# A change to a kernel

A Trainium2 kernel in raw Bass. Each change is traced through the code before it is run; then its result is given, and at the end why.

## The inputs

From the reference program:

~~~python
kernel_name = 'mk_macaron_d1_jaxref_r8_368061'
_drawn_inputs = setup_inputs
def setup_inputs(seed: int=0):
    np.random.seed(seed)
    _w = jnp.asarray
    def _L0_attn_setup():
        import jax, jax.numpy as jnp
        import numpy as np
        B, T, D = (8, 512, 128)
        def log_g(x):
            return jnp.where(x >= 0, jnp.log(jnp.maximum(x, 0) + 0.5), -jax.nn.softplus(-x))
        key = jax.random.key(seed)
        kx, kf, ki, kh = jax.random.split(key, 4)
        s = 1.0 / np.sqrt(D).astype(np.float32)
        return {'x': jax.random.normal(kx, (B, T, D), dtype=jnp.float32), 'Wf': jax.random.normal(kf, (D, D), dtype=jnp.float32) * s, 'Wi': jax.random.normal(ki, (D, D), dtype=jnp.float32) * s, 'Wh': jax.random.normal(kh, (D, D), dtype=jnp.float32) * s}
    _L0_attn_in = _L0_attn_setup()
    def _L0_ffn_setup():
        import jax, jax.numpy as jnp
        import numpy as np
        EPS = 1e-08
        def _ternary_linear(x, w):
            alpha = jnp.mean(jnp.abs(w))
            w_t = jnp.sign(w) * (jnp.abs(w) > 0.5 * alpha).astype(w.dtype)
            w_q = w + jax.lax.stop_gradient(w_t - w)
            d = x.shape[-1]
            rms = jnp.sqrt(jnp.sum(x * x, axis=-1, keepdims=True)) / jnp.sqrt(jnp.asarray(d, x.dtype))
            x_norm = x / (rms + EPS)
            return jnp.einsum('bsd,fd->bsf', x_norm, w_q)
        key = jax.random.key(seed)
        k1, k2, k3 = jax.random.split(key, 3)
        d_model, d_ff = (128, 512)
        B, S = (4, 512)
        x = jax.random.normal(k1, (B, S, d_model), dtype=jnp.float32)
        w_up = jax.random.normal(k2, (d_ff, d_model), dtype=jnp.float32) * 0.02
        w_down = jax.random.normal(k3, (d_model, d_ff), dtype=jnp.float32) * 0.02
        return {'x': x, 'w_up': w_up, 'w_down': w_down}
    _L0_ffn_in = _L0_ffn_setup()
    _d = {'L0_attn_x': _L0_attn_in['x'], 'L0_attn_Wf': _L0_attn_in['Wf'], 'L0_attn_Wi': _L0_attn_in['Wi'], 'L0_attn_Wh': _L0_attn_in['Wh'], 'L0_ffn_w_up': _L0_ffn_in['w_up'], 'L0_ffn_w_down': _L0_ffn_in['w_down']}
    _x0 = _d['L0_attn_x']
    _d['L0_attn_x'] = jax.random.normal(jax.random.fold_in(jax.random.key(seed), 1), (32, 256, 128), dtype=_x0.dtype)
    del _x0
    return _d
def setup_inputs(seed=0):
    import zlib
    import numpy as np
    out = dict(_drawn_inputs(seed))
    spreads = {}
    factors = {}
    for name, (base, spread) in spreads.items():
        noise = np.random.default_rng([zlib.crc32(name.encode()), seed]).standard_normal(out[name].shape)
        drawn = base * np.exp(spread * noise) if base else spread * noise
        out[name] = jnp.asarray(drawn.astype(out[name].dtype))
    for name, factor in factors.items():
        out[name] = (out[name] * factor).astype(out[name].dtype)
    return out
~~~

## The kernel

This version passes the check below.

~~~python
from contextlib import ExitStack
import concourse.bass as bass
from concourse import mybir
F32 = mybir.dt.float32
F16 = mybir.dt.float16
BF16 = mybir.dt.bfloat16
ALU = mybir.AluOpType
ACT = mybir.ActivationFunctionType
AXIS = mybir.AxisListType
P = 128
TILES = 4
GT = TILES * P
LN_EPS = 1e-5
RMS_EPS = 1e-8
H_SPLIT = 256.0
XN_SPLIT = 4096.0
POOL_TILES = 2
OFF_DIAGONAL = -float(2 ** 60)
def build_macaron(nc, x_in, w_f, w_i, w_h, w_up, w_down, x_out):
    batch, seq, d = x_in.shape
    dff = w_up.shape[0]
    chunks = dff // P
    tiles = batch * seq // P
    groups = tiles // TILES
    assert d == P and chunks == 4 and GT % seq == 0 and groups % 2 == 0
    x_src = x_in.rearrange("b s d -> (b s) d").rearrange("(n p) d -> p n d", p=P)
    x_dst = x_out.rearrange("b s d -> (b s) d").rearrange("(n p) d -> p n d", p=P)
    with ExitStack() as ctx:
        def sb(name, shape, dt=F32):
            return ctx.enter_context(nc.sbuf_tensor(name, shape, dt))
        def sem(name):
            return ctx.enter_context(nc.semaphore(name))
        X = sb("X", [P, tiles, d])
        ident = sb("ident", [P, P])
        ident16 = sb("ident16", [P, P], BF16)
        off_diag = sb("off_diag", [P, TILES, P], BF16)
        ones = sb("ones", [P, P])
        half = sb("half", [P, 4 * TILES])
        minus_half = sb("minus_half", [P, TILES])
        up_raw = sb("up_raw", [P, chunks, d])
        down_raw = sb("down_raw", [P, dff])
        gate_raw = sb("gate_raw", [P, 3, d])
        below = sb("below", [P, dff])
        up_t = sb("up_t", [P, dff])
        down_t = sb("down_t", [P, dff])
        abs_sum = sb("abs_sum", [P, 2])
        limit = sb("limit", [P, 4])
        up_w = sb("up_w", [P, dff], F16)
        down_w = sb("down_w", [P, chunks, d], F16)
        gate_w = sb("gate_w", [P, 3, d])
        st = sb("st", [P, 3, 2, TILES, 6])
        mv = [sb(f"mv{l}", [P, tiles, 2]) for l in range(3)]
        neg_mean = [sb(f"neg_mean{l}", [P, tiles]) for l in range(3)]
        shift = sb("shift", [P, tiles])
        rstd = [sb(f"rstd{l}", [P, tiles]) for l in range(3)]
        var_eps = [sb(f"var_eps{l}", [P, 2, 4 * TILES]) for l in range(3)]
        root = [sb(f"root{l}", [P, 2, 4 * TILES]) for l in range(3)]
        den = [sb(f"den{l}", [P, 2, 2 * TILES]) for l in range(3)]
        xn = sb("xn", [P, 2, TILES, d])
        xt_hi = sb("xt_hi", [P, 2, GT], F16)
        xt_lo = sb("xt_lo", [P, 2, GT], F16)
        h_hi = sb("h_hi", [P, 2, chunks, GT], F16)
        h_lo = sb("h_lo", [P, 2, chunks, GT], F16)
        h_half = sb("h_half", [P, 2, chunks, GT], F16)
        square_junk = sb("square_junk", [P, 2, TILES, P], BF16)
        ssq = sb("ssq", [P, 2, TILES])
        rms = sb("rms", [P, 2, TILES])
        rms_den = sb("rms_den", [P, 2, TILES])
        y_scale = sb("y_scale", [P, 2, TILES])
        xt = sb("xt", [P, 2, GT])
        sig_h = sb("sig_h", [P, 2, GT])
        sig_i = sb("sig_i", [P, 2, GT])
        cand = sb("cand", [P, 2, GT])
        inject = sb("inject", [P, 2, GT])
        hidden = sb("hidden", [P, 2, GT])
        T = ctx.enter_context(nc.psum_tensor("T", [P, GT], F32))
        G = ctx.enter_context(nc.psum_tensor("G", [P, TILES, P], F32))
        U01 = ctx.enter_context(nc.psum_tensor("U01", [P, 2, GT], F32))
        U23 = ctx.enter_context(nc.psum_tensor("U23", [P, 2, GT], F32))
        Y = ctx.enter_context(nc.psum_tensor("Y", [P, 2, TILES, d], F32))
        U = [U01, U23]
        Z = [[U01[:, 0, :], U01[:, 1, :], U23[:, 0, :]],
             [U23[:, 1, :], Y[:, 0].rearrange("p t d -> p (t d)"), Y[:, 1].rearrange("p t d -> p (t d)")]]
        O = G
        x_loaded = [sem(f"x_loaded{g}") for g in range(groups)]
        x_stored = sem("x_stored")
        w_up_loaded, w_down_loaded, w_gate_loaded = sem("w_up_loaded"), sem("w_down_loaded"), sem("w_gate_loaded")
        consts_set, ident_zero = sem("consts_set"), sem("ident_zero")
        wsum_done, wtotal_done, limit_done = sem("wsum_done"), sem("wtotal_done"), sem("limit_done")
        below_done, ternary_done = sem("below_done"), sem("ternary_done")
        w_turned, w_taken = sem("w_turned"), sem("w_taken")
        stats_done = [sem(f"stats_done{l}") for l in range(3)]
        mv_done = [sem(f"mv_done{l}") for l in range(3)]
        var_set = [sem(f"var_set{l}") for l in range(3)]
        root_done = [sem(f"root_done{l}") for l in range(3)]
        den_done = [sem(f"den_done{l}") for l in range(3)]
        rstd_done = [sem(f"rstd_done{l}") for l in range(3)]
        shift_done, xn_act_ready = sem("shift_done"), sem("xn_act_ready")
        xn_ready, xt_ready, xt_taken, hi_ready = sem("xn_ready"), sem("xt_ready"), sem("xt_taken"), sem("hi_ready")
        up_ready, gelu_done = sem("up_ready"), sem("gelu_done")
        h_hi_done, h_lo_done, h_half_done = sem("h_hi_done"), sem("h_lo_done"), sem("h_half_done")
        gram_done, ssq_done, rms_ready = sem("gram_done"), sem("ssq_done"), sem("rms_ready")
        rms_den_done, y_scale_done = sem("rms_den_done"), sem("y_scale_done")
        down_done, ffn_added = sem("down_done"), sem("ffn_added")
        gate_ready, sig_done, cand_done = sem("gate_ready"), sem("sig_done"), sem("cand_done")
        inject_done, scan_done = sem("inject_done"), sem("scan_done")
        turned_back, rnn_added = sem("turned_back"), sem("rnn_added")
        block = ctx.enter_context(nc.Block())
        def cols(g, n=TILES):
            return slice(g * TILES, g * TILES + n)
        def links(l):
            return [(l, g, 1) for g in range(groups if l == 1 else 4)] + \
                   [(l, g, 2) for g in range(groups if l == 1 else 4, groups, 2)]
        def link_of(l, g):
            return next(i for i, (_, first, n) in enumerate(links(l)) if first <= g < first + n)
        def by_both(n):
            return groups + 2 <= n < 2 * groups
        def of_ffn(F):
            return F % groups
        @block.sync
        def _(sp):
            for g in range(groups):
                if g == 2:
                    sp.wait_ge(w_up_loaded, 16)
                    sp.wait_ge(w_down_loaded, 16)
                sp.dma_start(X[:, cols(g), :], x_src[:, cols(g), :]).then_inc(x_loaded[g], 16)
            for g in range(groups):
                sp.wait_ge(ffn_added, groups + g + 1)
                sp.dma_start(x_dst[:, cols(g), :], X[:, cols(g), :]).then_inc(x_stored, 16)
            sp.wait_ge(x_stored, 16 * groups)
        @block.gpsimd
        def _(pool):
            eng = nc.gpsimd
            eng.memset(ident[:], 0.0).then_inc(ident_zero, 1)
            eng.memset(ones[:], 1.0).then_inc(consts_set, 1)
            eng.memset(half[:], 0.5).then_inc(consts_set, 1)
            eng.memset(minus_half[:], -0.5).then_inc(consts_set, 1)
            pool.wait_ge(ident_zero, 1)
            eng.affine_select(out=ident[:], in_=ident[:], compare_op=ALU.not_equal, fill=1.0, base=0,
                              pattern=[[-1, P]], channel_multiplier=1).then_inc(consts_set, 1)
            def gram_constants():
                eng.memset(ident16[:], 0.0).then_inc(ident_zero, 1)
                eng.memset(off_diag[:], OFF_DIAGONAL).then_inc(ident_zero, 1)
                pool.wait_ge(ident_zero, 3)
                eng.affine_select(out=ident16[:], in_=ident16[:], compare_op=ALU.not_equal, fill=1.0, base=0,
                                  pattern=[[-1, P]], channel_multiplier=1).then_inc(consts_set, 1)
                eng.affine_select(out=off_diag[:], in_=off_diag[:], compare_op=ALU.not_equal, fill=0.0, base=0,
                                  pattern=[[0, TILES], [-1, P]], channel_multiplier=1).then_inc(consts_set, 1)
            def ln_roots(i, l, first, n):
                w, par, s = n * TILES, i % 2, XN_SPLIT ** -2
                var = mv[l][:, cols(first, w), 1]
                pool.wait_ge(mv_done[l], i + 1)
                eng.tensor_scalar(var_eps[l][:, par, 0:w], var, s * RMS_EPS ** 2, LN_EPS * s * RMS_EPS ** 2,
                                  ALU.mult, ALU.add).then_inc(var_set[l], 1)
                eng.tensor_scalar(var_eps[l][:, par, w:2 * w], var, s, 1.0, ALU.mult, ALU.mult).then_inc(var_set[l], 1)
                eng.tensor_scalar(neg_mean[l][:, cols(first, w)], mv[l][:, cols(first, w), 0], -1.0, 1.0,
                                  ALU.mult, ALU.mult).then_inc(var_set[l], 1)
                pool.wait_ge(var_set[l], 3 * (i + 1))
                eng.tensor_tensor(root[l][:, par, 0:2 * w], var_eps[l][:, par, 0:2 * w], half[:, 0:2 * w],
                                  ALU.pow).then_inc(root_done[l], 1)
                pool.wait_ge(root_done[l], i + 1)
                eng.tensor_tensor(den[l][:, par, 0:w], root[l][:, par, 0:w], root[l][:, par, w:2 * w],
                                  ALU.add).then_inc(den_done[l], 1)
            def rnn_scales(g):
                pool.wait_ge(var_set[1], 2 * (g + 1))
                eng.tensor_tensor(rstd[1][:, cols(g)], var_eps[1][:, g % 2, 0:TILES], minus_half[:],
                                  ALU.pow).then_inc(rstd_done[1], 1)
                pool.wait_ge(rstd_done[1], g + 1)
                eng.tensor_tensor(shift[:, cols(g)], neg_mean[1][:, cols(g)], rstd[1][:, cols(g)],
                                  ALU.mult).then_inc(shift_done, 1)
            def norm(n):
                l, g = divmod(n, groups)
                pool.wait_ge(rstd_done[l], link_of(l, g) + 1)
                if n >= 2:
                    pool.wait_ge(xt_ready, n - 1)
                for t in range(POOL_TILES if by_both(n) else TILES):
                    c = g * TILES + t
                    m = eng.tensor_scalar(xn[:, n % 2, t, :], X[:, c, :], neg_mean[l][:, c:c + 1], rstd[l][:, c:c + 1],
                                          ALU.add, ALU.mult)
                m.then_inc(xn_ready, 1)
            def rms_step(F):
                par = F % 2
                pool.wait_ge(ssq_done, F + 1)
                eng.tensor_tensor(rms[:, par, :], ssq[:, par, :], half[:, 0:TILES], ALU.pow).then_inc(rms_ready, 1)
                pool.wait_ge(rms_ready, F + 1)
                eng.tensor_scalar(rms_den[:, par, :], rms[:, par, :], 2.0 * (2.0 / dff) ** 0.5, 2.0 * H_SPLIT * RMS_EPS,
                                  ALU.mult, ALU.add).then_inc(rms_den_done, 1)
            def inject_step(g):
                pool.wait_ge(cand_done, g + 1)
                pool.wait_ge(sig_done, 3 * g + 2)
                if g >= 2:
                    pool.wait_ge(scan_done, g - 1)
                eng.tensor_tensor(inject[:, g % 2, :], sig_i[:, g % 2, :], cand[:, g % 2, :], ALU.mult).then_inc(inject_done, 1)
            gram_constants()
            ln_roots(0, *links(0)[0])
            norm(0)
            ln_roots(1, *links(0)[1])
            norm(1)
            ln_roots(2, *links(0)[2])
            for s in range(0, 3 * groups):
                k, r, q = s, s - groups, s - 2 * groups
                if s + 2 < 3 * groups:
                    norm(s + 2)
                if 0 <= r < groups:
                    inject_step(r)
                if 0 <= s - 13 < groups:
                    rnn_scales(s - 13)
                if k == 0:
                    ln_roots(3, *links(0)[3])
                if k + 4 < groups and k % 2 == 1:
                    ln_roots(link_of(0, k + 3), *links(0)[link_of(0, k + 3)])
                if 0 <= s - 28 < groups and (s < 32 or s % 2 == 0):
                    ln_roots(link_of(2, s - 28), *links(2)[link_of(2, s - 28)])
                if 0 <= k - 1 < groups:
                    rms_step(k - 1)
                if 0 <= q - 1 < groups:
                    rms_step(q - 1 + groups)
            rms_step(2 * groups - 1)
        @block.scalar
        def _(act):
            eng = nc.scalar
            eng.dma_start(up_raw[:], w_up.rearrange("(c p) d -> p c d", p=P)).then_inc(w_up_loaded, 16)
            eng.dma_start(down_raw[:], w_down).then_inc(w_down_loaded, 16)
            for n, w in enumerate((w_h, w_i, w_f)):
                eng.dma_start(gate_raw[:, n, :], w).then_inc(w_gate_loaded, 16)
            act.preload_act_table(ACT.Gelu)
            def high_part(F):
                n = F if F < groups else F + groups
                act.wait_ge(xt_ready, n + 1)
                if F >= 2:
                    act.wait_ge(up_ready, 2 * F - 2)
                eng.copy(xt_hi[:, F % 2, :], T[:]).then_inc(hi_ready, 1)
            def rnn_moments(g):
                act.wait_ge(mv_done[1], g + 1)
                if g >= 2:
                    act.wait_ge(rstd_done[1], g - 1)
                eng.activation(var_eps[1][:, g % 2, 0:TILES], mv[1][:, cols(g), 1], ACT.Copy, bias=LN_EPS).then_inc(var_set[1], 1)
                eng.mul(neg_mean[1][:, cols(g)], mv[1][:, cols(g), 0], -1.0).then_inc(var_set[1], 1)
            def norm_rest(n):
                g = n - groups
                act.wait_ge(shift_done, g + 1)
                act.wait_ge(xt_ready, n - 1)
                for t in range(POOL_TILES, TILES):
                    c = g * TILES + t
                    m = eng.activation(xn[:, n % 2, t, :], X[:, c, :], ACT.Identity, bias=shift[:, c:c + 1],
                                       scale=rstd[1][:, c:c + 1])
                m.then_inc(xn_act_ready, 1)
            def gelu(F, part):
                act.wait_ge(up_ready, 2 * F + part + 1)
                eng.activation(U[part][:], U[part][:], ACT.Gelu, scale=1.0 / XN_SPLIT).then_inc(gelu_done, 1)
            def h_high(F, part):
                act.wait_ge(gelu_done, 2 * F + part + 1)
                if F >= 2:
                    act.wait_ge(down_done, F - 1)
                eng.mul(h_hi[:, F % 2, 2 * part:2 * part + 2, :], U[part][:], H_SPLIT).then_inc(h_hi_done, 1)
            def copy_turned(g):
                act.wait_ge(xt_ready, groups + g + 1)
                if g >= 2:
                    act.wait_ge(gate_ready, 3 * (g - 1))
                eng.copy(xt[:, g % 2, :], T[:]).then_inc(xt_taken, 1)
            def gate(g, n):
                act.wait_ge(gate_ready, 3 * g + n + 1)
                if n == 1 and g >= 2:
                    act.wait_ge(inject_done, g - 1)
                out = (sig_h[:, g % 2, :], sig_i[:, g % 2, :], Z[g % 2][2])[n]
                eng.activation(out, Z[g % 2][n], ACT.Sigmoid).then_inc(sig_done, 1)
            def turned(n):
                if groups <= n < 2 * groups:
                    copy_turned(n - groups)
                elif n < 3 * groups:
                    high_part(n if n < groups else n - groups)
            def sum_squares(F):
                act.wait_ge(gram_done, F + 1)
                if F >= 2:
                    act.wait_ge(rms_ready, F - 1)
                for t in range(TILES):
                    m = eng.activation(square_junk[:, F % 2, t, :], G[:, t, :], ACT.Relu, accum_out=ssq[:, F % 2, t:t + 1])
                m.then_inc(ssq_done, 1)
            def ffn(F, n_next):
                gelu(F, 0)
                turned(n_next)
                h_high(F, 0)
                gelu(F, 1)
                h_high(F, 1)
                if F not in (0, groups):
                    sum_squares(F - 1)
            act.wait_ge(w_turned, 1)
            eng.copy(up_w[:], Y[:, 0].rearrange("p t d -> p (t d)")).then_inc(w_taken, 1)
            high_part(0)
            act.wait_ge(w_turned, 2)
            eng.copy(gate_w[:], G[:, 0:3, :]).then_inc(w_taken, 1)
            for k in range(groups):
                if k == 1:
                    act.wait_ge(w_turned, 3)
                    eng.copy(down_w[:], Y[:, 1]).then_inc(w_taken, 1)
                ffn(k, k + 1)
                if k >= 12:
                    rnn_moments(k - 12)
            act.preload_act_table(ACT.Sigmoid)
            for r in range(groups):
                if r + 1 < groups:
                    turned(groups + r + 1)
                for n in range(3):
                    gate(r, n)
                if r == 0:
                    sum_squares(groups - 1)
                if by_both(groups + r + 2):
                    norm_rest(groups + r + 2)
                if r + 4 < groups:
                    rnn_moments(r + 4)
            act.preload_act_table(ACT.Gelu)
            turned(2 * groups)
            for k in range(groups):
                ffn(groups + k, 2 * groups + k + 1)
            sum_squares(2 * groups - 1)
        @block.tensor
        def _(pe):
            pe.wait_ge(consts_set, 4)
            pe.wait_ge(wsum_done, 2)
            pe.matmul(G[:, 0, 0:2], ones[:], abs_sum[:], start=True, stop=True).then_inc(wtotal_done, 1)
            pe.wait_ge(ternary_done, 1)
            for c in range(chunks):
                m = pe.transpose(Y[:, 0, c, :], up_t[:, c * P:(c + 1) * P], ident[:])
            m.then_inc(w_turned, 1)
            def turn(n):
                pe.wait_ge(xn_ready, n + 1)
                if by_both(n):
                    pe.wait_ge(xn_act_ready, n - groups - 1)
                if n >= 1:
                    pe.wait_ge(xt_taken, n)
                for t in range(TILES):
                    m = pe.transpose(T[:, t * P:(t + 1) * P], xn[:, n % 2, t, :], ident[:])
                m.then_inc(xt_ready, 1)
            def up(F, part):
                n = F if F < groups else F + groups
                if part == 0:
                    pe.wait_ge(xt_taken, n + 1)
                if F == 0:
                    pe.wait_ge(w_taken, 1)
                elif F == groups:
                    pe.wait_ge(sig_done, 3 * groups - 4 + 2 * part)
                    pe.wait_ge(cand_done, groups - 1 + part)
                    pe.wait_ge(scan_done, groups - 1)
                else:
                    pe.wait_ge(h_lo_done, 2 * F + part - 1)
                for c in range(2):
                    f0 = (2 * part + c) * P
                    pe.matmul(U[part][:, c, :], up_w[:, f0:f0 + P], xt_hi[:, F % 2, :], start=True, stop=False)
                    m = pe.matmul(U[part][:, c, :], up_w[:, f0:f0 + P], xt_lo[:, F % 2, :], start=False, stop=True)
                m.then_inc(up_ready, 1)
            def gram(F):
                par = F % 2
                pe.wait_ge(h_lo_done, 2 * F + 2)
                pe.wait_ge(h_half_done, 2 * F + 2)
                if F == 0:
                    pe.wait_ge(consts_set, 6)
                    pe.wait_ge(w_taken, 2)
                elif F == groups:
                    pe.wait_ge(rnn_added, groups)
                if F >= 1:
                    pe.wait_ge(ssq_done, F)
                pe.matmul(G[:].rearrange("p t d -> p (t d)"), ident16[:], off_diag[:].rearrange("p t d -> p (t d)"),
                          start=True, stop=False)
                for t in range(TILES):
                    for c in range(chunks):
                        hi, half_, lo = (part[:, par, c, t * P:(t + 1) * P] for part in (h_hi, h_half, h_lo))
                        pe.matmul(G[:, t, :], hi, half_, start=False, stop=False)
                        m = pe.matmul(G[:, t, :], hi, lo, start=False, stop=(t == TILES - 1 and c == chunks - 1))
                m.then_inc(gram_done, 1)
            def down(F):
                par = F % 2
                if F == 0:
                    pe.wait_ge(w_taken, 3)
                if F >= 2:
                    pe.wait_ge(ffn_added, F - 1)
                for t in range(TILES):
                    for c in range(chunks):
                        for part in (h_hi, h_lo):
                            m = pe.matmul(Y[:, par, t, :], part[:, par, c, t * P:(t + 1) * P], down_w[:, c, :],
                                          start=(c == 0 and part is h_hi), stop=(c == chunks - 1 and part is h_lo))
                m.then_inc(down_done, 1)
            def gates(g):
                pe.wait_ge(xt_taken, groups + g + 1)
                if g >= 2:
                    pe.wait_ge(cand_done, g - 1)
                    pe.wait_ge(sig_done, 3 * (g - 1))
                    pe.wait_ge(scan_done, g - 1)
                elif g == 0:
                    pe.wait_ge(h_lo_done, 2 * groups)
                for n in range(3):
                    if g == 1 and n >= 1:
                        pe.wait_ge(ffn_added, groups - 2 + n)
                    pe.matmul(Z[g % 2][n], gate_w[:, n, :], xt[:, g % 2, :], start=True, stop=True).then_inc(gate_ready, 1)
            def turn_back(g):
                pe.wait_ge(scan_done, g + 1)
                if g == 0:
                    pe.wait_ge(ssq_done, groups)
                else:
                    pe.wait_ge(rnn_added, g)
                for t in range(TILES):
                    m = pe.transpose(O[:, t, :], hidden[:, g % 2, t * P:(t + 1) * P], ident[:])
                m.then_inc(turned_back, 1)
            turn(0)
            pe.wait_ge(w_gate_loaded, 48)
            pe.wait_ge(limit_done, 1)
            for n in range(3):
                m = pe.transpose(G[:, n, :], gate_raw[:, n, :], ident[:])
            m.then_inc(w_turned, 1)
            up(0, 0)
            turn(1)
            up(0, 1)
            pe.wait_ge(ternary_done, 2)
            for c in range(chunks):
                m = pe.transpose(Y[:, 1, c, :], down_t[:, c * P:(c + 1) * P], ident[:])
            m.then_inc(w_turned, 1)
            for k in range(1, groups):
                up(k, 0)
                turn(k + 1)
                up(k, 1)
                gram(k - 1)
                down(k - 1)
            for r in range(groups):
                turn(groups + r + 1)
                gates(r)
                if r >= 1:
                    turn_back(r - 1)
                if r == 0:
                    gram(groups - 1)
                    down(groups - 1)
            up(groups, 0)
            turn(2 * groups + 1)
            up(groups, 1)
            turn_back(groups - 1)
            for k in range(1, groups):
                up(groups + k, 0)
                if k + 1 < groups:
                    turn(2 * groups + k + 1)
                up(groups + k, 1)
                gram(groups + k - 1)
                down(groups + k - 1)
            gram(2 * groups - 1)
            down(2 * groups - 1)
        @block.vector
        def _(dve):
            vec = nc.vector
            def weight_sum(n):
                dve.wait_ge((w_up_loaded, w_down_loaded)[n], 16)
                vec.tensor_reduce(abs_sum[:, n:n + 1], down_raw[:] if n else up_raw[:].rearrange("p c d -> p (c d)"),
                                  AXIS.X, ALU.add, apply_absolute_value=True).then_inc(wsum_done, 1)
            def weight_limits():
                dve.wait_ge(wtotal_done, 1)
                for n in range(2):
                    for sign in range(2):
                        m = vec.tensor_scalar(limit[:, 2 * n + sign:2 * n + sign + 1], G[:, 0, n:n + 1],
                                              (0.5 if sign == 0 else -0.5) / (dff * d), None, ALU.mult)
                m.then_inc(limit_done, 1)
                dve.wait_ge(limit_done, 1)
            def ternary_below(n, raw):
                if n:
                    dve.wait_ge(ternary_done, n)
                vec.tensor_scalar(below[:], raw, limit[:, 2 * n + 1:2 * n + 2], None, ALU.is_lt).then_inc(below_done, 1)
            def ternary(n, raw, out):
                dve.wait_ge(below_done, n + 1)
                vec.scalar_tensor_tensor(out=out[:], in0=raw, scalar=limit[:, 2 * n:2 * n + 1], in1=below[:],
                                         op0=ALU.is_gt, op1=ALU.subtract).then_inc(ternary_done, 1)
            def stats(l, g):
                if l == 0:
                    dve.wait_ge(x_loaded[g], 16)
                elif l == 1:
                    dve.wait_ge(ffn_added, g + 1)
                else:
                    dve.wait_ge(rnn_added, g + 1)
                for t in range(TILES):
                    m = vec.bn_stats(st[:, l, g % 2, t, :], X[:, g * TILES + t, :])
                m.then_inc(stats_done[l], 1)
            def mean_var(l, g):
                dve.wait_ge(stats_done[l], g + 1)
                for t in range(TILES):
                    m = vec.bn_aggr(mv[l][:, g * TILES + t, :], st[:, l, g % 2, t, :])
                _, first, n = links(l)[link_of(l, g)]
                if g == first + n - 1:
                    m.then_inc(mv_done[l], 1)
            def scales(i, l, first, n):
                dve.wait_ge(den_done[l], i + 1)
                vec.reciprocal(rstd[l][:, cols(first, n * TILES)], den[l][:, i % 2, 0:n * TILES]).then_inc(rstd_done[l], 1)
            def low_part(F):
                dve.wait_ge(hi_ready, F + 1)
                vec.tensor_tensor(xt_lo[:, F % 2, :], T[:], xt_hi[:, F % 2, :], ALU.subtract).then_inc(xt_taken, 1)
            def h_low(F, part):
                dve.wait_ge(h_hi_done, 2 * F + part + 1)
                vec.scalar_tensor_tensor(out=h_lo[:, F % 2, 2 * part:2 * part + 2, :], in0=U[part][:], scalar=H_SPLIT,
                                         in1=h_hi[:, F % 2, 2 * part:2 * part + 2, :],
                                         op0=ALU.mult, op1=ALU.subtract).then_inc(h_lo_done, 1)
            def h_halves(F, part):
                dve.wait_ge(h_hi_done, 2 * F + part + 1)
                if F >= 2:
                    dve.wait_ge(gram_done, F - 1)
                vec.tensor_scalar(h_half[:, F % 2, 2 * part:2 * part + 2, :], h_hi[:, F % 2, 2 * part:2 * part + 2, :],
                                  0.5, None, ALU.mult).then_inc(h_half_done, 1)
            def scale_y(F):
                dve.wait_ge(rms_den_done, F + 1)
                vec.reciprocal(y_scale[:, F % 2, :], rms_den[:, F % 2, :]).then_inc(y_scale_done, 1)
            def add_ffn(F):
                dve.wait_ge(y_scale_done, F + 1)
                dve.wait_ge(down_done, F + 1)
                for t in range(TILES):
                    xt_ = X[:, of_ffn(F) * TILES + t, :]
                    m = vec.scalar_tensor_tensor(out=xt_, in0=Y[:, F % 2, t, :], scalar=y_scale[:, F % 2, t:t + 1], in1=xt_,
                                                 op0=ALU.mult, op1=ALU.add)
                m.then_inc(ffn_added, 1)
            def candidate(g):
                dve.wait_ge(sig_done, 3 * g + 1)
                if g >= 2:
                    dve.wait_ge(inject_done, g - 1)
                vec.scalar_tensor_tensor(out=cand[:, g % 2, :], in0=Z[g % 2][0], scalar=0.5, in1=sig_h[:, g % 2, :],
                                         op0=ALU.add, op1=ALU.max).then_inc(cand_done, 1)
            def scan(g):
                dve.wait_ge(inject_done, g + 1)
                dve.wait_ge(sig_done, 3 * g + 3)
                if g >= 2:
                    dve.wait_ge(turned_back, g - 1)
                for b in range(GT // seq):
                    part = slice(b * seq, (b + 1) * seq)
                    m = vec.tensor_tensor_scan(hidden[:, g % 2, part], Z[g % 2][2][:, part], inject[:, g % 2, part],
                                               0.5, ALU.mult, ALU.add)
                m.then_inc(scan_done, 1)
            def add_rnn(g):
                dve.wait_ge(turned_back, g + 1)
                vec.tensor_tensor(X[:, cols(g), :], O[:], X[:, cols(g), :], ALU.add).then_inc(rnn_added, 1)
            def finish_ffn(k, q):
                for j, E in ((k - 2, k - 2), (q - 2, groups + q - 2)):
                    if 0 <= j < groups:
                        scale_y(E)
                        add_ffn(E)
            stats(0, 0)
            mean_var(0, 0)
            weight_sum(0)
            weight_sum(1)
            weight_limits()
            ternary_below(0, up_raw[:].rearrange("p c d -> p (c d)"))
            scales(0, *links(0)[0])
            ternary(0, up_raw[:].rearrange("p c d -> p (c d)"), up_t)
            stats(0, 1)
            mean_var(0, 1)
            stats(0, 2)
            mean_var(0, 2)
            low_part(0)
            scales(1, *links(0)[1])
            ternary_below(1, down_raw[:])
            ternary(1, down_raw[:], down_t)
            stats(0, 3)
            mean_var(0, 3)
            scales(2, *links(0)[2])
            for s in range(0, 3 * groups + 2):
                k, r, q = s, s - groups, s - 2 * groups
                F = k if k < groups else groups + q
                in_ffn = 0 <= k < groups or 0 <= q < groups
                if k + 4 < groups:
                    stats(0, k + 4)
                    mean_var(0, k + 4)
                if 0 <= r - 1 < groups:
                    scan(r - 1)
                if not in_ffn:
                    finish_ffn(k, q)
                if 0 <= r < groups:
                    candidate(r)
                if 0 <= s - 24 < groups:
                    stats(2, s - 24)
                    mean_var(2, s - 24)
                if in_ffn:
                    if F + 1 not in (groups, 2 * groups):
                        low_part(F + 1)
                    finish_ffn(k, q)
                    h_low(F, 0)
                    h_halves(F, 0)
                if in_ffn:
                    h_low(F, 1)
                    h_halves(F, 1)
                if 0 <= s - 11 < groups:
                    stats(1, s - 11)
                    mean_var(1, s - 11)
                if 0 <= r - 1 < groups:
                    add_rnn(r - 1)
                if r == groups - 1:
                    low_part(groups)
                if k == 0:
                    scales(3, *links(0)[3])
                if k + 4 < groups and k % 2 == 1:
                    scales(link_of(0, k + 3), *links(0)[link_of(0, k + 3)])
                if 0 <= s - 28 < groups and (s < 32 or s % 2 == 0):
                    scales(link_of(2, s - 28), *links(2)[link_of(2, s - 28)])
def kernel(**inputs):
    import numpy as np
    import concourse.bacc as bacc
    from concourse.bass_utils import run_bass_kernel_spmd as run
    names = ["L0_attn_x", "L0_attn_Wf", "L0_attn_Wi", "L0_attn_Wh", "L0_ffn_w_up", "L0_ffn_w_down"]
    nc = bacc.Bacc("TRN2", target_bir_lowering=False, num_devices=1)
    arrays, args = {}, []
    for name in names:
        a = np.ascontiguousarray(inputs[name])
        arrays[f"in_{name}"] = a
        args.append(nc.dram_tensor(f"in_{name}", a.shape, mybir.dt.from_np(a.dtype), kind="ExternalInput").ap())
    out = nc.dram_tensor("out_x", arrays["in_L0_attn_x"].shape, F32, kind="ExternalOutput").ap()
    build_macaron(nc, *args, out)
    return run(nc, [arrays], core_ids=[0]).results[0]["out_x"]
~~~

## The check

Each version is built for the chip and then run in the instruction-level simulator with its race detector on. The run must end, and the outputs must be finite and agree with the reference within bounds. A version can fail by a data race, a semaphore race, a deadlock, NaN or inf, wrong values, a read of memory that it has not written, or a refusal by the build. The simulator fills memory that was never written with NaN and refuses most reads of bytes that still belong to an earlier tile. The race detector takes semaphore waits and drains, with what follows from them, as order. Queue order serves between TensorE's matmuls and transposes, except in the row-tile case below; on another engine it does not order a compute instruction's write after an earlier compute instruction's read, whatever the distance. It also counts as data races, when nothing orders them, two engines on one PSUM bank and 32-partition quadrant, reads included; two matmuls from different row tiles of one tiling mode into one bank and quadrant; and two Pool instructions in which different Q7 cores both read or both write the same 16 partitions, the cores being counted from each operand's start partition. A wait on an engine's compute instruction covers its earlier compute instructions. Most reads of SBUF or PSUM bytes last written under another tensor's name are refused, padding included.

## Change 1, to the kernel above

~~~diff
--- before.py
+++ after.py
@@ -15,6 +15,7 @@
 H_SPLIT = 256.0
 XN_SPLIT = 4096.0
 POOL_TILES = 2
+HALF = P // 2
 OFF_DIAGONAL = -float(2 ** 60)
 def build_macaron(nc, x_in, w_f, w_i, w_h, w_up, w_down, x_out):
     batch, seq, d = x_in.shape
@@ -33,7 +34,7 @@
         X = sb("X", [P, tiles, d])
         ident = sb("ident", [P, P])
         ident16 = sb("ident16", [P, P], BF16)
-        off_diag = sb("off_diag", [P, TILES, P], BF16)
+        off_diag = sb("off_diag", [P, TILES, HALF], BF16)
         ones = sb("ones", [P, P])
         half = sb("half", [P, 4 * TILES])
         minus_half = sb("minus_half", [P, TILES])
@@ -87,6 +88,7 @@
         w_up_loaded, w_down_loaded, w_gate_loaded = sem("w_up_loaded"), sem("w_down_loaded"), sem("w_gate_loaded")
         consts_set, ident_zero = sem("consts_set"), sem("ident_zero")
         wsum_done, wtotal_done, limit_done = sem("wsum_done"), sem("wtotal_done"), sem("limit_done")
+        mask_done = sem("mask_done")
         below_done, ternary_done = sem("below_done"), sem("ternary_done")
         w_turned, w_taken = sem("w_turned"), sem("w_taken")
         stats_done = [sem(f"stats_done{l}") for l in range(3)]
@@ -144,8 +146,10 @@
                 pool.wait_ge(ident_zero, 3)
                 eng.affine_select(out=ident16[:], in_=ident16[:], compare_op=ALU.not_equal, fill=1.0, base=0,
                                   pattern=[[-1, P]], channel_multiplier=1).then_inc(consts_set, 1)
-                eng.affine_select(out=off_diag[:], in_=off_diag[:], compare_op=ALU.not_equal, fill=0.0, base=0,
-                                  pattern=[[0, TILES], [-1, P]], channel_multiplier=1).then_inc(consts_set, 1)
+                for n in range(2):
+                    eng.affine_select(out=off_diag[:], in_=off_diag[:], compare_op=ALU.not_equal, fill=0.0, base=-n * HALF,
+                                      pattern=[[0, TILES], [-1, HALF]], channel_multiplier=1).then_inc(mask_done, 1)
+                    pool.wait_ge(mask_done, n + 1)
             def ln_roots(i, l, first, n):
                 w, par, s = n * TILES, i % 2, XN_SPLIT ** -2
                 var = mv[l][:, cols(first, w), 1]
@@ -274,7 +278,7 @@
                 if F >= 2:
                     act.wait_ge(rms_ready, F - 1)
                 for t in range(TILES):
-                    m = eng.activation(square_junk[:, F % 2, t, :], G[:, t, :], ACT.Relu, accum_out=ssq[:, F % 2, t:t + 1])
+                    m = eng.activation(square_junk[:, F % 2, t, 0:HALF], G[:, t, 0:HALF], ACT.Relu, accum_out=ssq[:, F % 2, t:t + 1])
                 m.then_inc(ssq_done, 1)
             def ffn(F, n_next):
                 gelu(F, 0)
@@ -353,19 +357,24 @@
                 pe.wait_ge(h_lo_done, 2 * F + 2)
                 pe.wait_ge(h_half_done, 2 * F + 2)
                 if F == 0:
-                    pe.wait_ge(consts_set, 6)
+                    pe.wait_ge(consts_set, 5)
+                    pe.wait_ge(mask_done, 2)
                     pe.wait_ge(w_taken, 2)
                 elif F == groups:
                     pe.wait_ge(rnn_added, groups)
                 if F >= 1:
                     pe.wait_ge(ssq_done, F)
-                pe.matmul(G[:].rearrange("p t d -> p (t d)"), ident16[:], off_diag[:].rearrange("p t d -> p (t d)"),
-                          start=True, stop=False)
+                for n in range(2):
+                    pe.matmul(G[n * HALF:(n + 1) * HALF, :, 0:HALF], ident16[:, n * HALF:(n + 1) * HALF], off_diag[:],
+                              start=True, stop=False, tile_position=(0, n * HALF))
                 for t in range(TILES):
                     for c in range(chunks):
-                        hi, half_, lo = (part[:, par, c, t * P:(t + 1) * P] for part in (h_hi, h_half, h_lo))
-                        pe.matmul(G[:, t, :], hi, half_, start=False, stop=False)
-                        m = pe.matmul(G[:, t, :], hi, lo, start=False, stop=(t == TILES - 1 and c == chunks - 1))
+                        last = t == TILES - 1 and c == chunks - 1
+                        for part in (h_half, h_lo):
+                            for n in range(2):
+                                i = slice(t * P + n * HALF, t * P + (n + 1) * HALF)
+                                m = pe.matmul(G[n * HALF:(n + 1) * HALF, t, 0:HALF], h_hi[:, par, c, i], part[:, par, c, i],
+                                              start=False, stop=last and part is h_lo, tile_position=(0, n * HALF))
                 m.then_inc(gram_done, 1)
             def down(F):
                 par = F % 2
~~~

### Trace

1. Hunks in order.
- `HALF = P // 2` is 64.
- `off_diag` shrinks to [128, 4, 64] BF16.
- Semaphore `mask_done` is added.
- The last `affine_select` in `gram_constants` becomes two in-place passes that increment `mask_done` instead of `consts_set`, each followed by a Pool wait.
- `sum_squares` reads `G[:, t, 0:HALF]` and writes `square_junk[..., 0:HALF]`.
- `gram` waits `consts_set` 5 and `mask_done` 2. It seeds G with two 64-column matmuls and runs its products as 64×64 diagonal blocks with `tile_position=(0, n * HALF)`.

2. `consts_set` count. The increments left are `ones`, `half`, `minus_half`, `ident` and `ident16`, five in all. The first PE wait is 4, covering up to `ident`, as Pool issues that fourth; `ident16` is fifth, behind `pool.wait_ge(ident_zero, 3)`. The gram wait is 5, and no wait on 6 remains. Count and waits agree.

3. `mask_done`. Pool issues pass 0 (+1), waits 1, issues pass 1 (+1), waits 2. PE waits 2. Each wait follows its own increment on Pool's queue, so nothing circular appears. Pool goes on to `ln_roots(0, ...)` only after both passes, and neither pass depends on another engine. No hang comes from here.

4. Mask contents. The memset fills all of `off_diag` with -2^60 and increments `ident_zero`; the wait for 3 covers it, so the first in-place read is ordered. The affine value is `base + p - j`, with j from 0 to 63.
- Pass 0 (base 0): zero at p = j, so partitions 0..63 get a 0 at column p. For p = 64 the value is at least 1, so nothing changes there.
- Pass 1 (base -64): zero at p = j + 64, so partitions 64..127 get a 0 at column p - 64. For p = 63 the value is at most -1, so the first pass survives.

Can pass 1 race with pass 0, both reading and writing one buffer? `pool.wait_ge(mask_done, n + 1)` with n = 0 stands between them. Input and output start at partition 0, so each Q7 core keeps to its own 16 partitions in any case.

5. Seed matmul shapes.
- n = 0: lhsT `ident16[:, 0:64]` has K = 128, M = 64; rhs `off_diag[:]` is [128, 4, 64], so N = 256; the output `G[0:64, :, 0:64]` is [64, 4, 64].
- n = 1: lhsT `ident16[:, 64:128]`, output `G[64:128, :, 0:64]`. Row m of the product is `off_diag[64 + m]`, which holds 0 at column m.

The output stays in one 2 KiB bank: G is 4 × 128 fp32 = 512 elements. The largest column index is 3·128 + 63 = 447. Operand patterns have a partition dim and two element dims, inside the four-dim form the Trainium skill gives for engine operands on its SBUF page. BF16 meets BF16. Whether the builder accepts a three-dim pattern in this call is not visible in the printed lines; the shapes of the two sides match.

6. Tile position. All operands in SBUF start at partition 0, so the row position is 0. Outputs start at partitions 0 and 64, which match columns 0 and 64. The Trainium skill's TensorE page requires the column position to match the output's start partition, at 0, 32, 64 or 96; `(0, 0)` and `(0, 64)` do. K = 128 fills all rows, so there is one row tile throughout. Two column tiles may share a bank over disjoint partitions, so the row-tile conflict is not met.

7. Do the two `start=True` seeds destroy each other's written bits? The Trainium skill's PSUM page says a first matmul clears its bank only over the 32-partition quadrants that it writes. n = 0 clears quadrants 0 and 1; n = 1 clears quadrants 2 and 3. Each seed then sets bits on its strided columns (0..63, 128..191, 256..319, 384..447). The accumulating products write exactly these columns, so they add. The seed for n = 1 is issued before any product, and it touches quadrants that no n = 0 product uses. The bits hold.

8. Products by hand. At t = 0, c = 0, part `h_half`, n = 0: `i = 0:64`, lhsT `h_hi[:, par, 0, 0:64]`, rhs `h_half[:, par, 0, 0:64]`, output `G[0:64, 0, 0:64]`. With n = 1: `i = 64:128`, output `G[64:128, 0, 0:64]`. Middle trip t = 2, c = 1, n = 1: `i = 320:384`, output `G[64:128, 2, 0:64]`. Last, t = 3, c = 3, `h_lo`, n = 1: `i = 448:512`, `stop` true; the n = 0 partner also stops. Token t·128 + p meets itself at column p mod 64, exactly where the seed is 0. Each diagonal gathers hi·half + hi·lo over four chunks, the same terms as before. Off-diagonal cells retain about -2^60, and Relu makes them 0.

9. `m.then_inc(gram_done, 1)` sits on the last matmul (n = 1). Does it cover the n = 0 matmul in the other column tile, issued just before? The TensorE page states that matmuls complete in program order, tiles included. Hence the ACT wait `gram_done >= F + 1` covers both halves.

10. Reader. `G[:, t, 0:64]` spans partitions 0..127, both written by the seeds and products. Columns 64..127 may hold old transposes but are not read by `sum_squares`. The accumulator sums 64 values, one of them the diagonal, into `ssq[:, F % 2, t]`, as intended. `square_junk` 0:64 is only written; rewriting it two steps on stands behind `rms_ready >= F - 1`.

11. G reuse. gram(0) overwrites the transposed gate weights behind `w_taken` 2, which is the `gate_w` copy. Later trips wait `ssq_done >= F`, so ACT has finished reading all four tiles. F = groups = 16 waits `rnn_added` 16. In the middle phase `turn_back(0)` waits `ssq_done` 16, then writes full 128-column transposes; `add_rnn` therefore reads no columns left by the narrower gram. No two engines overlap on this bank.

12. h buffers. `h_halves(F)` for F >= 2 waits `gram_done >= F - 1`, and the last gram matmul still covers every reader of `h_half`. `h_hi` and `h_lo` are also guarded by `down_done`, issued after gram on PE. The waits for `h_lo_done` and `h_half_done` at 2F + 2 still precede both halves. Space only shrinks.

13. Weighing. Mask, block indices, bits and counts all agree. The riskiest new access is the pair of strided `start=True` seeds into one bank from two column tiles; it is closed by the clear being limited to the written quadrants, with `G[n * HALF:(n + 1) * HALF, ...]` on 64-partition boundaries. What remains open is acceptance of the three-dim operands and `tile_position` by the builder, for which no contrary line appears. The forecast is a pass.

Verdict before the run: it passes the check (chance of passing: 90 in 100).

### Result

The version passed the check. It also gave the right result on a Trainium2 chip.

## Why change 1 passed

A near version failed with a data race:

~~~text
RaceCondition: Serialization hazard (Pool instruction with Q7 core 4 reading SBUF partitions 64-79 then Pool instruction with Q7 core 0 reading SBUF partitions 64-79): the earlier instruction is Pool instruction #13 and engine Pool is only synchronized with Pool instructions through #12 when the current instruction issues; two Q7 cores both reading, or both writing, the same 16 SBUF partitions at the same time can corrupt data and hang the Pool engine (seen on trn2 hardware). Make the Pool engine wait for the earlier instruction's completion before it issues the current one.
Earlier instruction:
[cut]
~~~

From that version to this one:

~~~diff
--- before.py
+++ after.py
@@ -89,4 +89,5 @@
         consts_set, ident_zero = sem("consts_set"), sem("ident_zero")
         wsum_done, wtotal_done, limit_done = sem("wsum_done"), sem("wtotal_done"), sem("limit_done")
+        mask_done = sem("mask_done")
         below_done, ternary_done = sem("below_done"), sem("ternary_done")
         w_turned, w_taken = sem("w_turned"), sem("w_taken")
@@ -147,7 +148,7 @@
                                   pattern=[[-1, P]], channel_multiplier=1).then_inc(consts_set, 1)
                 for n in range(2):
-                    part = off_diag[n * HALF:(n + 1) * HALF]
-                    eng.affine_select(out=part, in_=part, compare_op=ALU.not_equal, fill=0.0, base=0,
-                                      pattern=[[0, TILES], [-1, HALF]], channel_multiplier=1).then_inc(consts_set, 1)
+                    eng.affine_select(out=off_diag[:], in_=off_diag[:], compare_op=ALU.not_equal, fill=0.0, base=-n * HALF,
+                                      pattern=[[0, TILES], [-1, HALF]], channel_multiplier=1).then_inc(mask_done, 1)
+                    pool.wait_ge(mask_done, n + 1)
             def ln_roots(i, l, first, n):
                 w, par, s = n * TILES, i % 2, XN_SPLIT ** -2
@@ -357,5 +358,6 @@
                 pe.wait_ge(h_half_done, 2 * F + 2)
                 if F == 0:
-                    pe.wait_ge(consts_set, 7)
+                    pe.wait_ge(consts_set, 5)
+                    pe.wait_ge(mask_done, 2)
                     pe.wait_ge(w_taken, 2)
                 elif F == groups:
~~~

The easiest place to break was the mask build on Pool. The near version selected on `off_diag[n * HALF:(n + 1) * HALF]`. For n = 1 that operand starts at partition 64, and Q7 cores are counted from the start partition (as the check states, and the message agrees), so core 0 reads partitions 64-79.

The message's earlier reader, core 4 on 64-79, is likely the `ident16` select, which starts at partition 0. `pool.wait_ge(ident_zero, 3)` covers Pool only through the `off_diag` memset, which fits "synchronized with Pool instructions through #12", with #13 the next select. The two read different tensors, but the same 16 partitions through two cores. The message calls that a hazard.

Here `out=off_diag[:], in_=off_diag[:]` starts at 0, so core 4 serves 64-79 in both selects. `base=-n * HALF` replaces the partition slice: its diagonal meets p = j for n = 0 and p = j + 64 for n = 1, and changes nothing else.

Both passes now rewrite the same bytes. `pool.wait_ge(mask_done, n + 1)` orders the second after the first, since by the check queue order on Pool does not order a write after an earlier read. Dropping that wait was not run.

The trace in hindsight. The forecast was right. Step 4 decided it: "Input and output start at partition 0, so each Q7 core keeps to its own 16 partitions in any case". It applied this to the two passes; the `ident16` select before them, the near version's likely partner, was not compared, and step 13 ranked the strided seeds as riskier. Steps 5 and 13 left open whether the builder takes three-dim operands with `tile_position`; the build and the chip's right result settle that for these shapes.

To carry over. When a Pool instruction is narrowed to a partition slice, count Q7 cores from each operand's start partition and compare them with every neighbouring Pool instruction not yet waited on, even one on another tensor. If full-height passes replace the slices, check the wait between passes that rewrite the same bytes.
